# Filler matmuls on the tensor engine in two idle stretches: before the first attention scores and before the first expert rows

A Trainium2 kernel in raw Bass, reviewed for correctness before it was run.

## The reference

~~~python
import numpy as np
import jax
import jax.numpy as jnp
def _softmax(x, axis=-1):
    return jax.nn.softmax(x, axis=axis)
def _gelu(x):
    return jax.nn.gelu(x, approximate=True)
def _silu(x):
    return jax.nn.silu(x)
def _sigmoid(x):
    return jax.nn.sigmoid(x)
def _layernorm(x, axis=-1, eps=1e-05):
    m = jnp.mean(x, axis=axis, keepdims=True)
    v = jnp.var(x, axis=axis, keepdims=True)
    return (x - m) / jnp.sqrt(v + eps)
def _scatter_add(tgt, idx, src, axis=0):
    return tgt.at[idx].add(src)
def _segment_sum(src, seg, n):
    return jax.ops.segment_sum(src, seg, n)
kernel_name = 'mk_xattn_ffn_d2_seqx_r8_4cc5ed'
def setup_inputs(seed: int=0):
    np.random.seed(seed)
    _w = jnp.asarray
    def _rec_inputs():
        import jax
        import jax.numpy as jnp
        _rk = jax.random.key(seed)
        x = -0.0002928 + 1 * jax.random.normal(jax.random.fold_in(_rk, 1), (32, 128, 128), jnp.float32)
        _lenS = 128 - jax.random.randint(jax.random.fold_in(_rk, 7), (32,), 0, max(1, 128 // 4) + 1, jnp.int32)
        _lenS2 = 128 - jax.random.randint(jax.random.fold_in(_rk, 8), (32,), 0, max(1, 128 // 4) + 1, jnp.int32)
        _ctx_1024P = jax.random.normal(jax.random.fold_in(_rk, 11), (32, 16, 128), jnp.float32)
        _ctx_1024c = jax.random.dirichlet(jax.random.fold_in(_rk, 511), 0.3 * jnp.ones((16,), jnp.float32), (32, 128))
        _ctx_1024t = jnp.einsum('bsk,bkd->bsd', _ctx_1024c, _ctx_1024P)
        _ctx_1024t = _ctx_1024t * jax.lax.rsqrt(jnp.mean(jnp.square(_ctx_1024t)) + 1e-12) * 0.953939
        ctx_1024 = -1.39393e-06 + 0.999914 * (_ctx_1024t + 0.3 * jax.random.normal(jax.random.fold_in(_rk, 611), (32, 128, 128), jnp.float32))
        _validS = jnp.arange(128)[None, :] < _lenS[:, None]
        _validS2 = jnp.arange(128)[None, :] < _lenS2[:, None]
        _causal = jnp.tril(jnp.ones((128, 128), dtype=bool))
        mask_BxSxS2_ik1 = jnp.where(jnp.broadcast_to(_validS2[:, None, :], (32, 128, 128)), 1, 0).astype(jnp.int32)
        return (x, ctx_1024, mask_BxSxS2_ik1)
    x, ctx_1024, mask_BxSxS2_ik1 = _rec_inputs()
    def _L0_xattn_setup():
        import jax, jax.numpy as jnp
        import numpy as np
        import math
        D_MODEL = 128
        N_HEADS = 16
        D_K = D_MODEL // N_HEADS
        ROPE_BASE = 10000.0
        def rope_cos_sin(seq_len, d_k, base=ROPE_BASE, dtype=jnp.float32):
            inv_freq = 1.0 / base ** (jnp.arange(0, d_k, 2, dtype=dtype) / d_k)
            pos = jnp.arange(seq_len, dtype=dtype)
            freqs = jnp.outer(pos, inv_freq)
            return (jnp.cos(freqs), jnp.sin(freqs))
        def apply_rope(x, cos, sin):
            x1 = x[..., 0::2]
            x2 = x[..., 1::2]
            c = cos[None, None]
            s = sin[None, None]
            r1 = x1 * c - x2 * s
            r2 = x1 * s + x2 * c
            return jnp.stack([r1, r2], axis=-1).reshape(x.shape)
        key = jax.random.key(seed)
        ks = jax.random.split(key, 7)
        B, T = (2, 256)
        scale = 1.0 / math.sqrt(D_MODEL)
        return {'query': jax.random.normal(ks[0], (B, T, D_MODEL), jnp.float32), 'key': jax.random.normal(ks[1], (B, T, D_MODEL), jnp.float32), 'value': jax.random.normal(ks[2], (B, T, D_MODEL), jnp.float32), 'Wq': jax.random.normal(ks[3], (D_MODEL, D_MODEL), jnp.float32) * scale, 'Wk': jax.random.normal(ks[4], (D_MODEL, D_MODEL), jnp.float32) * scale, 'Wv': jax.random.normal(ks[5], (D_MODEL, D_MODEL), jnp.float32) * scale, 'Wo': jax.random.normal(ks[6], (D_MODEL, D_MODEL), jnp.float32) * scale}
    _L0_xattn_all = _L0_xattn_setup()
    _L0_xattn_in = {k: v for k, v in _L0_xattn_all.items() if k in ('Wq', 'Wk', 'Wv', 'Wo')}
    del _L0_xattn_all
    def _L0_ffn_setup():
        import jax, jax.numpy as jnp
        import numpy as np
        EPS = 1e-05
        def _quantize(W):
            gamma = jnp.mean(jnp.abs(W))
            return jnp.clip(jnp.round(W / (gamma + EPS)), -1.0, 1.0)
        key = jax.random.key(seed)
        k_x, k_w1, k_b1, k_w2, k_b2 = jax.random.split(key, 5)
        n_embd = 128
        d_ff = 4 * n_embd
        B, S = (4, 512)
        bound1 = 1.0 / np.sqrt(n_embd)
        bound2 = 1.0 / np.sqrt(d_ff)
        x = jax.random.normal(k_x, (B, S, n_embd), dtype=jnp.float32)
        W1 = jax.random.uniform(k_w1, (d_ff, n_embd), jnp.float32, -bound1, bound1)
        b1 = jax.random.uniform(k_b1, (d_ff,), jnp.float32, -bound1, bound1)
        W2 = jax.random.uniform(k_w2, (n_embd, d_ff), jnp.float32, -bound2, bound2)
        b2 = jax.random.uniform(k_b2, (n_embd,), jnp.float32, -bound2, bound2)
        return {'x': x, 'W1': W1, 'b1': b1, 'W2': W2, 'b2': b2}
    _L0_ffn_all = _L0_ffn_setup()
    _L0_ffn_in = {k: v for k, v in _L0_ffn_all.items() if k in ('W1', 'b1', 'W2', 'b2')}
    del _L0_ffn_all
    def _L1_xattn_setup():
        import jax, jax.numpy as jnp
        import numpy as np
        E = 128
        HQ = 16
        HK = 4
        D = E // HQ
        G = HQ // HK
        KVE = D * HK
        B = 2
        N = 256
        LN_EPS = 1e-05
        def _xavier(k, fan_out, fan_in):
            std = np.sqrt(2.0 / (fan_in + fan_out)).astype(np.float32)
            return jax.random.normal(k, (fan_out, fan_in), jnp.float32) * std
        key = jax.random.key(seed)
        ks = jax.random.split(key, 8)
        return {'query': jax.random.normal(ks[0], (B, N, E), jnp.float32), 'key': jax.random.normal(ks[1], (B, N, E), jnp.float32), 'value': jax.random.normal(ks[2], (B, N, E), jnp.float32), 'adj': jax.random.randint(ks[3], (B, N, N), 0, 2, jnp.int32), 'Wq': _xavier(ks[4], E, E), 'bq': jnp.zeros((E,), jnp.float32), 'Wk': _xavier(ks[5], KVE, E), 'bk': jnp.zeros((KVE,), jnp.float32), 'Wv': _xavier(ks[6], KVE, E), 'bv': jnp.zeros((KVE,), jnp.float32), 'Wo': _xavier(ks[7], E, E), 'bo': jnp.zeros((E,), jnp.float32), 'ln_g': jnp.ones((E,), jnp.float32), 'ln_b': jnp.zeros((E,), jnp.float32)}
    _L1_xattn_all = _L1_xattn_setup()
    _L1_xattn_in = {k: v for k, v in _L1_xattn_all.items() if k in ('Wq', 'bq', 'Wk', 'bk', 'Wv', 'bv', 'Wo', 'bo', 'ln_g', 'ln_b')}
    del _L1_xattn_all
    def _L1_ffn_setup():
        import jax, jax.numpy as jnp
        import numpy as np
        NUM_EXPERTS = 8
        IN_FEATURES = 128
        HIDDEN_FEATURES = 512
        GATE_DIM = 16
        EPS = 0.0001
        key = jax.random.key(seed)
        ks = jax.random.split(key, 7)
        hidden_states = jax.random.normal(ks[0], (1, 256, IN_FEATURES), dtype=jnp.float32)
        wg_red = jax.random.normal(ks[1], (GATE_DIM, IN_FEATURES), dtype=jnp.float32) * 0.02
        wg = jax.random.normal(ks[2], (NUM_EXPERTS, GATE_DIM), dtype=jnp.float32)
        w1 = jax.random.uniform(ks[3], (NUM_EXPERTS, IN_FEATURES, HIDDEN_FEATURES), dtype=jnp.float32)
        b1 = jax.random.uniform(ks[4], (NUM_EXPERTS, HIDDEN_FEATURES), dtype=jnp.float32)
        w2 = jax.random.uniform(ks[5], (NUM_EXPERTS, HIDDEN_FEATURES, IN_FEATURES), dtype=jnp.float32)
        b2 = jax.random.uniform(ks[6], (NUM_EXPERTS, IN_FEATURES), dtype=jnp.float32)
        return {'hidden_states': hidden_states, 'wg_red': wg_red, 'wg': wg, 'w1': w1, 'b1': b1, 'w2': w2, 'b2': b2}
    _L1_ffn_all = _L1_ffn_setup()
    _L1_ffn_in = {k: v for k, v in _L1_ffn_all.items() if k in ('wg_red', 'wg', 'w1', 'b1', 'w2', 'b2')}
    del _L1_ffn_all
    return {'x': x, 'ctx_1024': ctx_1024, 'mask_BxSxS2_ik1': mask_BxSxS2_ik1, 'L0_xattn_Wq': _L0_xattn_in['Wq'], 'L0_xattn_Wk': _L0_xattn_in['Wk'], 'L0_xattn_Wv': _L0_xattn_in['Wv'], 'L0_xattn_Wo': _L0_xattn_in['Wo'], 'L0_ffn_W1': _L0_ffn_in['W1'], 'L0_ffn_b1': _L0_ffn_in['b1'], 'L0_ffn_W2': _L0_ffn_in['W2'], 'L0_ffn_b2': _L0_ffn_in['b2'], 'L1_xattn_Wq': _L1_xattn_in['Wq'], 'L1_xattn_bq': _L1_xattn_in['bq'], 'L1_xattn_Wk': _L1_xattn_in['Wk'], 'L1_xattn_bk': _L1_xattn_in['bk'], 'L1_xattn_Wv': _L1_xattn_in['Wv'], 'L1_xattn_bv': _L1_xattn_in['bv'], 'L1_xattn_Wo': _L1_xattn_in['Wo'], 'L1_xattn_bo': _L1_xattn_in['bo'], 'L1_xattn_ln_g': _L1_xattn_in['ln_g'], 'L1_xattn_ln_b': _L1_xattn_in['ln_b'], 'L1_ffn_wg_red': _L1_ffn_in['wg_red'], 'L1_ffn_wg': _L1_ffn_in['wg'], 'L1_ffn_w1': _L1_ffn_in['w1'], 'L1_ffn_b1': _L1_ffn_in['b1'], 'L1_ffn_w2': _L1_ffn_in['w2'], 'L1_ffn_b2': _L1_ffn_in['b2']}
def reference(x, ctx_1024, mask_BxSxS2_ik1, L0_xattn_Wq, L0_xattn_Wk, L0_xattn_Wv, L0_xattn_Wo, L0_ffn_W1, L0_ffn_b1, L0_ffn_W2, L0_ffn_b2, L1_xattn_Wq, L1_xattn_bq, L1_xattn_Wk, L1_xattn_bk, L1_xattn_Wv, L1_xattn_bv, L1_xattn_Wo, L1_xattn_bo, L1_xattn_ln_g, L1_xattn_ln_b, L1_ffn_wg_red, L1_ffn_wg, L1_ffn_w1, L1_ffn_b1, L1_ffn_w2, L1_ffn_b2):
    import jax
    import jax.numpy as jnp
    def _L0_xattn_ref(query, key, value, Wq, Wk, Wv, Wo):
        import jax, jax.numpy as jnp
        import numpy as np
        import math
        D_MODEL = 128
        N_HEADS = 16
        D_K = D_MODEL // N_HEADS
        ROPE_BASE = 10000.0
        def rope_cos_sin(seq_len, d_k, base=ROPE_BASE, dtype=jnp.float32):
            inv_freq = 1.0 / base ** (jnp.arange(0, d_k, 2, dtype=dtype) / d_k)
            pos = jnp.arange(seq_len, dtype=dtype)
            freqs = jnp.outer(pos, inv_freq)
            return (jnp.cos(freqs), jnp.sin(freqs))
        def apply_rope(x, cos, sin):
            x1 = x[..., 0::2]
            x2 = x[..., 1::2]
            c = cos[None, None]
            s = sin[None, None]
            r1 = x1 * c - x2 * s
            r2 = x1 * s + x2 * c
            return jnp.stack([r1, r2], axis=-1).reshape(x.shape)
        B, Tq, _ = query.shape
        Tk = key.shape[1]
        Q = (query @ Wq.T).reshape(B, Tq, N_HEADS, D_K).transpose(0, 2, 1, 3)
        K = (key @ Wk.T).reshape(B, Tk, N_HEADS, D_K).transpose(0, 2, 1, 3)
        V = (value @ Wv.T).reshape(B, Tk, N_HEADS, D_K).transpose(0, 2, 1, 3)
        cos_q, sin_q = rope_cos_sin(Tq, D_K)
        cos_k, sin_k = rope_cos_sin(Tk, D_K)
        Q = apply_rope(Q, cos_q, sin_q)
        K = apply_rope(K, cos_k, sin_k)
        scores = jnp.einsum('bhqd,bhkd->bhqk', Q, K) / math.sqrt(D_K)
        attn = jax.nn.softmax(scores, axis=-1)
        out = jnp.einsum('bhqk,bhkd->bhqd', attn, V)
        out = out.transpose(0, 2, 1, 3).reshape(B, Tq, D_MODEL)
        return out @ Wo.T
    def _L0_ffn_ref(x, W1, b1, W2, b2):
        import jax, jax.numpy as jnp
        import numpy as np
        EPS = 1e-05
        def _quantize(W):
            gamma = jnp.mean(jnp.abs(W))
            return jnp.clip(jnp.round(W / (gamma + EPS)), -1.0, 1.0)
        Wq1 = _quantize(W1)
        Wq2 = _quantize(W2)
        h = jax.nn.relu(jnp.einsum('bsd,fd->bsf', x, Wq1) + b1)
        out = jnp.einsum('bsf,df->bsd', h, Wq2) + b2
        return out
    def _L1_xattn_ref(query, key, value, adj, Wq, bq, Wk, bk, Wv, bv, Wo, bo, ln_g, ln_b):
        import jax, jax.numpy as jnp
        import numpy as np
        E = 128
        HQ = 16
        HK = 4
        D = E // HQ
        G = HQ // HK
        KVE = D * HK
        B = 2
        N = 256
        LN_EPS = 1e-05
        def _xavier(k, fan_out, fan_in):
            std = np.sqrt(2.0 / (fan_in + fan_out)).astype(np.float32)
            return jax.random.normal(k, (fan_out, fan_in), jnp.float32) * std
        b, n, _ = query.shape
        q = query @ Wq.T + bq
        k = key @ Wk.T + bk
        v = value @ Wv.T + bv
        q = q.reshape(b, n, HQ, D).transpose(0, 2, 1, 3) / np.float32(np.sqrt(D))
        q = q.reshape(b, HK, G, n, D).transpose(0, 2, 1, 3, 4)
        k = k.reshape(b, n, HK, D).transpose(0, 2, 1, 3)
        v = v.reshape(b, n, HK, D).transpose(0, 2, 1, 3)
        sim = jnp.einsum('bghnd,bhsd->bghns', q, k)
        causal = jnp.tril(jnp.ones((n, n), bool))
        mask = causal[None, None, None, :, :] & (adj != 0)[:, None, None, :, :]
        neg = jnp.finfo(sim.dtype).min
        sim = jnp.where(mask, sim, neg)
        attn = jax.nn.softmax(sim, axis=-1)
        out = jnp.einsum('bghns,bhsd->bghnd', attn, v)
        out = out.transpose(0, 3, 2, 1, 4).reshape(b, n, E)
        mu = out.mean(-1, keepdims=True)
        var = jnp.mean(jnp.square(out - mu), -1, keepdims=True)
        out = (out - mu) / jnp.sqrt(var + LN_EPS) * ln_g + ln_b
        return out @ Wo.T + bo
    def _L1_ffn_ref(hidden_states, wg_red, wg, w1, b1, w2, b2):
        import jax, jax.numpy as jnp
        import numpy as np
        NUM_EXPERTS = 8
        IN_FEATURES = 128
        HIDDEN_FEATURES = 512
        GATE_DIM = 16
        EPS = 0.0001
        b, t, c = hidden_states.shape
        x = hidden_states.reshape(-1, c)
        xr = x @ wg_red.T
        wg_unit = wg / jnp.maximum(jnp.linalg.norm(wg, axis=1, keepdims=True), EPS)
        logits = xr @ wg_unit.T
        gates = jax.nn.softmax(logits, axis=1)
        indices_s = jnp.argmax(gates, axis=1)
        scores = jnp.max(gates, axis=1)
        E = wg.shape[0]
        out = jnp.zeros_like(x)
        for e in range(E):
            mask = (indices_s == e).astype(x.dtype)[:, None]
            h = jax.nn.gelu(x @ w1[e] + b1[e], approximate=False)
            out = out + mask * (h @ w2[e] + b2[e])
        out = out * scores[:, None]
        return out.reshape(b, t, c)
    x = x + _L0_xattn_ref(_layernorm(x, axis=-1), ctx_1024, ctx_1024, L0_xattn_Wq, L0_xattn_Wk, L0_xattn_Wv, L0_xattn_Wo)
    x = x + _L0_ffn_ref(_layernorm(x, axis=-1), L0_ffn_W1, L0_ffn_b1, L0_ffn_W2, L0_ffn_b2)
    x = x + _L1_xattn_ref(_layernorm(x, axis=-1), ctx_1024, ctx_1024, mask_BxSxS2_ik1, L1_xattn_Wq, L1_xattn_bq, L1_xattn_Wk, L1_xattn_bk, L1_xattn_Wv, L1_xattn_bv, L1_xattn_Wo, L1_xattn_bo, L1_xattn_ln_g, L1_xattn_ln_b)
    x = x + _L1_ffn_ref(_layernorm(x, axis=-1), L1_ffn_wg_red, L1_ffn_wg, L1_ffn_w1, L1_ffn_b1, L1_ffn_w2, L1_ffn_b2)
    return x
_drawn_inputs = setup_inputs
def setup_inputs(seed=0):
    import zlib
    import numpy as np
    out = dict(_drawn_inputs(seed))
    spreads = {'L1_xattn_bq': (0.0, 0.8),
     'L1_xattn_bk': (0.0, 0.8),
     'L1_xattn_bv': (0.0, 0.8),
     'L1_xattn_bo': (0.0, 0.8),
     'L1_xattn_ln_g': (1.0, 0.6),
     'L1_xattn_ln_b': (0.0, 0.8)}
    factors = {'L0_ffn_b1': 7.748,
     'L0_ffn_b2': 8.0,
     'L1_xattn_Wq': 8.0,
     'L1_xattn_Wk': 8.0,
     'L1_xattn_Wv': 5.888,
     'L1_xattn_Wo': 5.828,
     'L1_ffn_b1': 8.0,
     'L1_ffn_w2': 2.752,
     'L1_ffn_b2': 8.0}
    for name, (base, spread) in spreads.items():
        noise = np.random.default_rng([zlib.crc32(name.encode()), seed]).standard_normal(out[name].shape)
        drawn = base * np.exp(spread * noise) if base else spread * noise
        out[name] = jnp.asarray(drawn.astype(out[name].dtype))
    for name, factor in factors.items():
        out[name] = (out[name] * factor).astype(out[name].dtype)
    return out
~~~

## The kernel before

This version passed the check below.

Parts that the change does not touch are left out, as marked.

~~~python
from contextlib import ExitStack
from functools import partial
import numpy as np
import concourse.bass as bass
from concourse import mybir
ALU = mybir.AluOpType
ACT = mybir.ActivationFunctionType
AX = mybir.AxisListType
F32 = mybir.dt.float32
BF16 = mybir.dt.bfloat16
F16 = mybir.dt.float16
I32 = mybir.dt.int32
B, S, D = 32, 128, 128
HEADS, DK = 16, 8
KV1 = 4
FF = 512
FC = FF // 128
EXPERTS, GATE = 8, 16
QUARTERS = 4
HQ = HEADS // QUARTERS
PAIR = 2 * S
PAIRS = B // 2
BODY = 6
AHEAD = 8
START = -4
EARLY = 8
NB = (B - AHEAD) // BODY
QSLOT = (0, 0, 1, 0, 1, 2)
KSLOT = (0, 1, 0, 2, 1, 0)
SLOTS = len(QSLOT)
STRIDE = 8
MAXROW = SLOTS
TILE = 64
VW = DK + 1
VCOL = 32
HALF = VCOL // 2
GROUPS = ((0, 2), (2, 8), (8, 16), (16, 24), (24, 32))
SCALE = float(1.0 / np.sqrt(np.float32(DK)))
MASKED = -float(2.0 ** 100)
LN_EPS = 1e-5
RW = 2 * D + 4
SCORE_AT, TOKEN_AT = 2 * D, 2 * D + 1
TOKENS = B * S
BLOCKS = B + EXPERTS - 1
DUMMIES = BLOCKS - B
REGION = TOKENS + 128
TURNS = 3
LAST = B + 6
BIG_ROUND = 12582912.0
def build(nc, a, out):
    ctx = ExitStack()
    with ctx:
        def sb(name, shape, dt=F32):
            return ctx.enter_context(nc.sbuf_tensor(name, shape, dt))
        sems = {}
        def sem(name):
            if name not in sems:
                sems[name] = ctx.enter_context(nc.semaphore(name))
# ... lines 59 to 61 left out
        SCORE = ctx.enter_context(nc.psum_tensor("score", [128, 2, 512], F32))
        SCORET = ctx.enter_context(nc.psum_tensor("scoreT", [128, 2, 512], F32))
        bank = [SCORE[:, 0, :], SCORE[:, 1, :], SCORET[:, 0, :], SCORET[:, 1, :]]
        bank += [ctx.enter_context(nc.psum_tensor(f"bank{i}", [128, 512], F32)) for i in range(4, 8)]
        PVOUT = bank[4]
        MAXT = bank[7][:, 264:328].bitcast(BF16)
        XNT, VAL = bank[5][:, 0:PAIR], bank[5][:, PAIR:2 * PAIR]
        HEADED = bank[5][:, 0:HEADS * HALF]
        QK = bank[6]
        OUTT, OUTP, OUTX = bank[7][:, 0:128], bank[7][:, 136:264], bank[7][:, 128:264]
        SUMS, FOLD = bank[7][:, 328:330], bank[7][:, 376:512]
        RANKS = bank[4][:, 256:256 + 2 * EXPERTS]
        BASE = bank[6][:, PAIR:PAIR + 2 * EXPERTS]
        XR = sb("XR", [128, B, RW])
        X = XR[:, :, D:2 * D]
        LX = XR[:, :, D - EXPERTS:2 * D]
        LOGITS = XR[:, :, D - EXPERTS:D]
# ... lines 79 to 104 left out
        WGR = sb("WGR", [GATE, 128])
# ... lines 106 to 152 left out
        XA = [sb(f"XA{i}", [128, D])[:] for i in range(TURNS)]
        XB = [sb(f"XB{i}", [128, RW - D])[:] for i in range(TURNS)]
# ... lines 155 to 190 left out
        rows_d = nc.dram_tensor("expert_rows", [(EXPERTS + 1) * REGION, RW], F32, kind="Internal").ap()
# ... lines 192 to 214 left out
        X_CHUNKS = 4
        FIRST_LOADED, LOADED, EXPERTS_LOADED = 16 * len(first_loads), 16 * len(other_loads), 16 * len(expert_loads)
# ... lines 217 to 225 left out
        def run_early(step, p):
            if isinstance(p, int) and p >= PAIRS - EARLY:
                run(step, p - (PAIRS - EARLY) - AHEAD)
        def body_loop(eng, step, first=-AHEAD, before=None, end=B + 3):
            for t in range(first, BODY):
                if before and t in before:
# ... lines 232 to 267 left out
        def block_loop(eng, step, first, end):
            body["entered"] = False
            for j in range(first, 2 * TURNS):
                step(j, j % TURNS, j // TURNS + 1)
            body["entered"] = True
            with eng.Fori(1, BLOCKS // TURNS // 2) as i:
                for r in range(2 * TURNS):
                    step(i * (2 * TURNS) + r, r % TURNS, i * 2 + (r // TURNS + 1))
            body["entered"] = True
            for j in range(BLOCKS - TURNS, end):
                step(j, j % TURNS, j // TURNS + 1)
        block = ctx.enter_context(nc.Block())
        @block.sync
        def _(sp):
# ... lines 282 to 335 left out
            step = attention(0)
            for t in range(-AHEAD, START):
                run(step, t)
                if t == -AHEAD + 1:
# ... lines 340 to 344 left out
            sp.wait_ge(sem("zeros_set"), 1)
            body_loop(sp, step, START)
            for dst, src in expert_loads:
                sp.dma_start(dst, src).then_inc(sem("experts_loaded"), 16)
            sp.wait_ge(sem("zeros_set"), 1)
            sp.dma_start(rows_d[0:DUMMIES * 128, 0:2 * D].rearrange("(n p) w -> p n w", p=128),
                         zero.unsqueeze(1).broadcast_to([128, DUMMIES, 2 * D])).then_inc(sem("rows_blank"), 16)
            sp.dma_start(rows_d[0:DUMMIES * 128, 2 * D:RW], a["tails"][0:DUMMIES * 128]).then_inc(sem("rows_blank"), 16)
            sp.dma_start(blank[:, :, 2 * D:RW], a["tails"][DUMMIES * 128:].rearrange("(e p) w -> p e w", p=128)
                         ).then_inc(sem("tails_loaded"), 16)
            body_loop(sp, attention(1))
            sp.wait_ge(sem("tails_loaded"), 16)
            sp.wait_ge(sem("ends_ready"), 1)
            for e in range(EXPERTS // 2):
                row = sp.value_load(ends[0:1, e:e + 1], min_val=0, max_val=(EXPERTS + 1) * REGION - 128)
# ... lines 360 to 365 left out
            def load_x(j, r, row):
                sp.wait_ge(sem("b_y_ready"), count(j - TURNS + 1))
                sp.wait_ge(sem("b_numbered"), count(j - TURNS + 1))
                sp.dma_start(XB[r], rows_d[bass.ds(row, 128), D:RW]).then_inc(sem(f"xb_loaded{r}"), 16)
            sp.wait_ge(sem("expert_ready"), 1)
            sp.wait_ge(sem("rows_blank"), 16 * (2 + EXPERTS))
            sp.wait_ge(sem("scattered"), 16 * B)
# ... lines 373 to 385 left out
        def _(pe):
            pe.wait_ge(sem("first_loaded"), FIRST_LOADED)
            def quantize_sums():
                pe.wait_ge(sem("abs_summed"), 2)
                nc.tensor.matmul(SUMS, ones[:], qred[:], start=True, stop=True).then_inc(sem("abs_total"), 1)
            def attention(L):
                T0, P0 = L * B, L * PAIRS
                n_kv = (HEADS, KV1)[L]
                m = n_kv * DK
                NORM = (2, 4)[L]
                WQ, WK, WV, WO = ((W0[:, 0, :], W0[:, 2, :], W0[:, 4, :], W0[:, 5, :]) if L == 0 else
# ... lines 397 to 406 left out
                def project_q(k, half):
                    p = pair(k)
                    if is_pair(p) and half <= 1 - L:
# ... lines 410 to 415 left out
                        mm = nc.tensor.matmul(QK[:, half * PAIR:(half + 1) * PAIR], W0[:, 1, :] if half else WQ, xnT[:],
                                              start=True, stop=True)
                        if half == 1 - L:
                            mm.then_inc(sem("q_projected"), 1)
                def base_logits(k):
                    p = pair(k)
                    if is_pair(p):
# ... lines 423 to 426 left out
                        for i in range(2):
                            nc.tensor.matmul(BASE[:, i * EXPERTS:(i + 1) * EXPERTS], xnT[:, i * S:(i + 1) * S], Wc[:],
                                             start=True, stop=True)
                def project_k(k, half):
                    p, b = pair(k), turn(k)
                    if is_pair(p) and half <= 1 - L:
# ... lines 433 to 439 left out
                        mm = nc.tensor.matmul(QK[:, half * PAIR:(half + 1) * PAIR], W0[:, 3, :] if half else WK, ctxT[b][:],
                                              start=True, stop=True)
                        if half == 1 - L:
                            mm.then_inc(sem("k_projected"), 1)
                def project_v(k, t):
                    p, b = pair(k), turn(k)
                    if is_pair(p):
# ... lines 447 to 450 left out
                        for h in range(2):
                            o = VAL[:, h * 128:h * 128 + m]
                            mm = nc.tensor.matmul(o, ctxT[b][:, h * S:(h + 1) * S], WV, start=True, stop=True)
                        mm.then_inc(sem("v_projected"), 1)
                def masks(out, of_stationary, of_moving):
                    for r in range(2):
                        nc.tensor.matmul(out[:, r, :].rearrange("p (h n) -> p h n", h=HQ), of_stationary,
                                         of_moving.unsqueeze(1).broadcast_to([128, HQ, 128]),
                                         start=True, stop=False, skip_group_check=True)
                def scores(t, half, k):
                    if not is_batch(t):
# ... lines 462 to 468 left out
                    if L:
                        masks(SCORE, negI[:], mask[:, k % BODY, :])
                    for i in range(HQ):
                        h = half * HQ + i
                        kv = h if L == 0 else half
                        for r in range(2):
                            rows = slice(r * TILE, (r + 1) * TILE)
                            mm = nc.tensor.matmul(SCORE[:, r, i * 128:(i + 1) * 128], Qs[pb][rows, h, tb * S:(tb + 1) * S],
                                                  Ks[pb][rows, kv, tb * S:(tb + 1) * S],
                                                  start=(L == 0), stop=True, skip_group_check=bool(L))
                    mm.then_inc(sem("scores_ready"), 1)
                def scoresT(t, half, k):
# ... lines 481 to 486 left out
                    if L:
                        masks(SCORET, mask[:, k % BODY, :], negI[:])
                        for r in range(2):
                            rows = slice(r * TILE, (r + 1) * TILE)
                            mm = nc.tensor.matmul(SCORET[:, r, :].rearrange("p (h q) -> p h q", h=HQ),
                                                  Ks[pb][rows, half, tb * S:(tb + 1) * S],
                                                  Qs[pb][rows, half * HQ:(half + 1) * HQ, tb * S:(tb + 1) * S],
                                                  start=False, stop=True, skip_group_check=True)
                    else:
                        for i in range(HQ):
                            h = half * HQ + i
                            for r in range(2):
                                rows = slice(r * TILE, (r + 1) * TILE)
                                mm = nc.tensor.matmul(SCORET[:, r, i * 128:(i + 1) * 128], Ks[pb][rows, h, tb * S:(tb + 1) * S],
                                                      Qs[pb][rows, h, tb * S:(tb + 1) * S], start=True, stop=True)
                    mm.then_inc(sem("scoresT_ready"), 1)
                def pairs_before(p):
# ... lines 504 to 507 left out
                def pv(t, half, k):
# ... lines 509 to 516 left out
                    for r in range(2):
                        c = half * 2 + r
                        for i in range(HQ):
                            at = (packed_head(c, i) if L == 0 else c) * VCOL - r * HALF
                            mm = nc.tensor.matmul(PVOUT[VCOL * i:VCOL * (i + 1), half * 128:(half + 1) * 128],
# ... lines 522 to 535 left out
                def max_transpose(t):
                    if not isinstance(t, int) or t - 3 <= B:
                        pe.wait_ge(sem("attn_added"), count((t + T0) - 3))
                    if is_batch(t):
# ... lines 540 to 543 left out
                        nc.tensor.transpose(MAXT, negp[:].rearrange("p r d h -> p (r d h)"),
                                            eyeb[:]).then_inc(sem("negmax_transposed"), 1)
                def out_transpose(t):
                    if is_batch(t):
# ... lines 548 to 550 left out
                def out_project(t):
                    if is_batch(t):
                        if is_batch(t + 3):
                            pe.wait_ge(sem("negmaxT_ready"), t + T0 + 4)
                        pe.wait_ge(sem("outT_ready"), t + T0 + 1)
                        mm = nc.tensor.matmul(OUTX if L else OUTP, oT[:], WO, start=True, stop=True)
                        mm.then_inc(sem("out_projected"), 1)
                def ranks(k):
                    u, b = pair(k), turn(k)
                    if is_pair(u):
                        pe.wait_ge(sem("chosen_ready"), u + 1)
                        pe.wait_ge(sem("ranks_read"), count(u))
                        nc.tensor.matmul(RANKS, before[:], chosen[:, b, :, :].rearrange("p t e -> p (t e)"),
                                         start=True, stop=False, skip_group_check=True)
                        nc.tensor.matmul(RANKS[:, EXPERTS:], onesh[:], chosen[:, b, 0, :],
                                         start=False, stop=False, skip_group_check=True)
                        nc.tensor.matmul(RANKS.rearrange("p (t e) -> p t e", e=EXPERTS), onesh[:],
                                         sums[:, b:b + 1, :].broadcast_to([128, 2, EXPERTS]),
                                         start=False, stop=True, skip_group_check=True).then_inc(sem("ranked"), 1)
                def project(j, half):
                    if j % 2 == 0:
# ... lines 572 to 596 left out
            def ffn(early):
                def transposes(p, b):
                    if is_pair(p):
                        pe.wait_ge(sem("f_xn_ready"), 2 * p + 2)
                        pe.wait_ge(sem("f_xnT_ready"), count(p - 1))
                        for h in range(2):
                            mm = nc.tensor.transpose(bank[b][:, h * S:(h + 1) * S], fxn[:, b, h, :], eye[:])
                        mm.then_inc(sem("f_transposed"), 1)
                def up(p, b):
                    if is_pair(p):
                        pe.wait_ge(sem("f_xnT_ready"), p + 1)
                        for c in range(FC):
                            if c % 2 == 0:
                                pe.wait_ge(sem("f_relu"), count(FC * (p - 1) + c + 2))
                            mm = nc.tensor.matmul(bank[2 + c // 2][:, c % 2 * PAIR:(c % 2 + 1) * PAIR], F1[:, c * 128:(c + 1) * 128],
                                                  fxnT[:, b, :], start=True, stop=True)
                            if c % 2 == 1:
                                mm.then_inc(sem("f_up"), 1)
                def down(p, b):
                    pe.wait_ge(sem("f_relu"), FC * (p + 1))
                    for h in range(2):
                        pe.wait_ge(sem("f_added"), count(2 * p + h - 1))
                        for c in range(FC):
                            mm = nc.tensor.matmul(bank[(4, 7)[h]][:, 0:128], hT[:, b, c, h * S:(h + 1) * S], F2[:, c, :],
                                                  start=(c == 0), stop=(c == FC - 1))
                        mm.then_inc(sem("f_down"), 1)
                def step(p, b):
                    transposes(p + 2, b)
                    up(p + 1, 1 - b)
                    down(p, b)
                    run_early(early, p)
                def first_transposes():
                    pe.wait_ge(sem("maxima"), 2 * B)
                    transposes(0, 0)
                    transposes(1, 1)
                def first_up():
                    pe.wait_ge(sem("exp_done"), 2 * B)
                    pe.wait_ge(sem("quantized"), 2)
                    up(0, 0)
                def rest():
                    pe.wait_ge(sem("ln_folded"), 3)
                    pe.wait_ge(sem("attn_added"), B)
                    pair_loop(pe, step)
                    pe.wait_ge(sem("f_added"), 2 * PAIRS)
                return first_transposes, first_up, rest
            def counts():
                pe.wait_ge(sem("summed"), 2 * PAIRS)
                nc.tensor.matmul(bank[6][:, 0:EXPERTS], onesh[:], sums[:, PAIRS % TURNS, :], start=True, stop=True
                                 ).then_inc(sem("counted"), 1)
            def experts():
                def step(j, r, turn):
                    n1, n2 = (r + 1) % TURNS, (r + 2) % TURNS
                    if not isinstance(j, int) or j + 2 < BLOCKS:
                        pe.wait_ge(sem(f"xa_loaded{n2}"), 16 * (turn + (r + 2) // TURNS))
                        pe.wait_ge(sem("b_xT_ready"), count(j + 2))
                        nc.tensor.transpose(bank[0][:, 0:128], XA[n2], eye[:]).then_inc(sem("b_transposed"), 1)
                    if not isinstance(j, int) or 0 <= j + 1 < BLOCKS:
                        if isinstance(j, int) and j + 2 >= BLOCKS:
                            pe.wait_ge(sem("b_xT_ready"), j + 2)
                        pe.wait_ge(sem("b_picked"), count(j + 2))
                        for c in range(FC):
                            mm = nc.tensor.matmul(bank[1 + n1][:, c * 128:(c + 1) * 128], W1e[n1][:, c * 128:(c + 1) * 128], bxT[n1],
                                                  start=True, stop=True)
                        mm.then_inc(sem("b_up"), 1)
                    if not isinstance(j, int) or 0 <= j < BLOCKS:
                        e = pe.value_load(expert[0:1, bass.ds(j, 1)], min_val=0, max_val=EXPERTS - 1)
                        pe.wait_ge(sem("b_y_ready"), count(j + 1 - TURNS))
                        nc.tensor.matmul(bank[4 + r][:, 0:D], thrice[:], bpieces[:, bass.ds(e, 1), :].rearrange("p o n -> p (o n)"),
                                         start=True, stop=False)
                        pe.wait_ge(sem("b_gelu"), count(j + 1))
                        for c in range(FC):
                            mm = nc.tensor.matmul(bank[4 + r][:, 0:D], bhT[r][:, c * 128:(c + 1) * 128],
                                                  M2[:, bass.ds(e, 1), c:c + 1, :].rearrange("p o c n -> p (o c n)"),
                                                  start=False, stop=(c == FC - 1))
                        mm.then_inc(sem("b_down"), 1)
                pe.wait_ge(sem("biases_cut"), 1)
                block_loop(pe, step, -2, BLOCKS)
            step = attention(0)
            for t in range(-AHEAD, START):
                run(step, t)
            pe.wait_ge(sem("weights_loaded"), LOADED)
            def gate_turn():
                pe.wait_ge(sem("gate_unit"), 5)
                nc.tensor.transpose(FOLD[0:GATE, 0:EXPERTS], wgs[:, 1, :], eye[0:EXPERTS, 0:EXPERTS]).then_inc(sem("gate_T"), 1)
            def gate_through():
                pe.wait_ge(sem("gate_unitT"), 1)
                nc.tensor.matmul(FOLD[:, 0:EXPERTS], WGR[:], wgT[:], start=True, stop=True).then_inc(sem("gate_joined"), 1)
            def gate_sums():
                pe.wait_ge(sem("gate_plain"), 1)
                nc.tensor.matmul(FOLD[:, 0:EXPERTS], ones[:], Wcp[:], start=True, stop=True).then_inc(sem("gate_total"), 1)
            def gate_of_output():
                pe.wait_ge(sem("gate_centred"), 1)
                nc.tensor.matmul(FOLD[:, 0:EXPERTS], W1OT[:], Wc[:], start=True, stop=True).then_inc(sem("gate_output"), 1)
            def bias_through():
                pe.wait_ge(sem("ln_scaled"), 4)
                nc.tensor.matmul(FOLD, lnb[:], W1X[:], start=True, stop=False, skip_group_check=True)
                nc.tensor.matmul(FOLD[:, 0:EXPERTS], bob[:], Wc[:], start=False, stop=True, skip_group_check=True
                                 ).then_inc(sem("ln_summed"), 1)
            def column_sums():
                nc.tensor.matmul(FOLD, ones[:], W1G[:], start=True, stop=True).then_inc(sem("ln_summed"), 1)
            def sums_and_transposes():
                column_sums()
                first_transposes()
            early = attention(1)
            first_transposes, first_up, rest = ffn(early)
            body_loop(pe, step, START, {B - 7: quantize_sums, B - 5: gate_turn, B - 4: gate_through, B - 3: gate_sums,
                                        B - 2: gate_of_output, B - 1: bias_through, B: sums_and_transposes, B + 1: first_up})
            rest()
            body_loop(pe, early, EARLY - AHEAD, {B + 4: counts}, LAST)
            experts()
        @block.scalar
        def _(act):
            act.wait_ge(sem("ones_set"), 1)
            nc.scalar.activation(warm[:], ones[:, 0:1], ACT.Exp).then_inc(sem("warm"), 1)
            def attention(L):
                T0, P0 = L * B, L * PAIRS
                def evac_xnT(k):
                    p = pair(k)
                    if is_pair(p):
                        act.wait_ge(sem("xn_transposed"), p + P0 + 1)
                        act.wait_ge(sem("q_projected"), count(p + P0))
                        nc.scalar.copy(xnT[:], XNT).then_inc(sem("xnT_ready"), 1)
                def whole(k, which):
                    p = pair(k)
                    if is_pair(p):
                        nm = "qk"[which]
                        act.wait_ge(sem(f"{nm}_projected"), p + P0 + 1)
                        act.wait_ge(sem(f"{nm}_pieces"), count(3 * (p + P0)))
                        nc.scalar.activation(full[which][:], QK[:, 0:PAIR], ACT.Identity, bias=cols[:, which:which + 1]
                                             ).then_inc(sem(f"{nm}_full"), 1)
                def high(k, which):
                    p = pair(k)
                    if is_pair(p):
                        nm = "qk"[which]
                        act.wait_ge(sem(f"{nm}_full"), p + P0 + 1)
                        act.wait_ge(sem(f"stacked{L}{turn(k)}"), count(16 * (SLOTS + 1) * (turns(k) - 1)))
                        nc.scalar.copy(pieces[turn(k)][:, 3 * which, :], full[which][:]).then_inc(sem(f"{nm}_high"), 1)
                def values(k):
                    p = pair(k)
                    if is_pair(p):
                        n_kv = (HEADS, KV1)[L]
                        src = VAL.rearrange("p (b n) -> p b n", b=2)[:, :, 0:n_kv * DK]
                        j = k % BODY
                        act.wait_ge(sem("v_projected"), p + P0 + 1)
                        act.wait_ge(sem("pv_done"), count(4 * (p + P0) - 8))
                        nc.scalar.copy(Vc[:, j:j + 2, 0:n_kv * VCOL].rearrange("p b (h e) -> p b h e", e=VCOL)[:, :, :, 0:DK],
                                       src.rearrange("p b (h d) -> p b h d", d=DK)).then_inc(sem("v_ready"), 1)
                def exps(t, half):
                    if is_batch(t):
                        act.wait_ge(sem("scoresT_ready"), 2 * (t + T0) + half + 1)
                        act.wait_ge(sem("pv_done"), count(2 * (t + T0) + half - 1))
                        nc.scalar.activation(P32[:, half * 2:half * 2 + 2, :], SCORET[:], ACT.Exp, scale=SCALE).then_inc(sem("exp_done"), 1)
                def evac_outs(t):
                    if is_batch(t):
                        act.wait_ge(sem("pv_done"), 2 * (t + T0) + 2)
# ... lines 752 to 819 left out
            def ffn(early):
                def evac_xnT(p, b):
                    if is_pair(p):
                        act.wait_ge(sem("f_transposed"), p + 1)
                        act.wait_ge(sem("f_up"), count(2 * (p - 1)))
                        nc.scalar.copy(fxnT[:, b, :], bank[b][:, 0:PAIR]).then_inc(sem("f_xnT_ready"), 1)
                def relus(p, b):
                    if is_pair(p):
                        for c in range(FC):
                            act.wait_ge(sem("f_up"), 2 * p + c // 2 + 1)
                            act.wait_ge(sem("f_down"), count(2 * (p - 1)))
                            nc.scalar.activation(hT[:, b, c, :], bank[2 + c // 2][:, c % 2 * PAIR:(c % 2 + 1) * PAIR], ACT.Relu,
                                                 bias=F1b[:, c:c + 1]).then_inc(sem("f_relu"), 1)
                def step(p, b):
# ... lines 834 to 843 left out
            def experts():
                def step(j, r, turn):
                    n1, n2 = (r + 1) % TURNS, (r + 2) % TURNS
                    if not isinstance(j, int) or j + 2 < BLOCKS:
                        act.wait_ge(sem("b_transposed"), count(j + 3))
                        nc.scalar.copy(bxT[n2], bank[0][:, 0:128]).then_inc(sem("b_xT_ready"), 1)
                    if not isinstance(j, int) or 0 <= j + 1 < BLOCKS:
                        act.wait_ge(sem("b_up"), count(j + 2))
                        for c in range(FC):
                            ins = nc.scalar.activation(bhT[n1][:, c * 128:(c + 1) * 128], bank[1 + n1][:, c * 128:(c + 1) * 128],
                                                       ACT.Gelu, bias=b1e[n1][:, c:c + 1])
                        ins.then_inc(sem("b_gelu"), 1)
                nc.scalar.activation(warm[:], ones[:, 0:1], ACT.Gelu).then_inc(sem("warm"), 1)
                block_loop(act, step, -2, BLOCKS)
            step = attention(0)
            for t in range(-AHEAD, START):
                run(step, t)
                if t == -AHEAD + 2:
# ... lines 862 to 865 left out
            first_evacs, rest = ffn(early)
            body_loop(act, step, START, {B + 1: first_evacs})
            rest()
            body_loop(act, early, EARLY - AHEAD, None, LAST)
            act.wait_ge(sem("tails_loaded"), 16)
            act.wait_ge(sem("ends_ready"), 1)
            for e in range(EXPERTS // 2, EXPERTS):
                row = act.value_load(ends[0:1, e:e + 1], min_val=0, max_val=(EXPERTS + 1) * REGION - 128)
# ... lines 874 to 876 left out
        def _(pool):
# ... lines 878 to 892 left out
            def x_shift(name, tiles, n, index):
                nc.gpsimd.tensor_tensor(xsd[:, tiles], xmv[:, tiles, 1], powers[:, 5:6].broadcast_to([128, n]), ALU.add
                                        ).then_inc(sem(name + "_rstd"), 1)
                pool.wait_ge(sem(name + "_rstd"), 3 * index + 1)
                nc.gpsimd.tensor_tensor(xrs[:, tiles], xsd[:, tiles], powers[:, 0:1].broadcast_to([128, n]), ALU.pow
                                        ).then_inc(sem(name + "_rstd"), 1)
                pool.wait_ge(sem(name + "_rstd"), 3 * index + 2)
# ... lines 900 to 909 left out
            def attention(L):
# ... lines 911 to 948 left out
                def add_bias(k):
                    p = pair(k)
                    if is_pair(p):
                        pool.wait_ge(sem("xn_ready"), 2 * (p + P0) + 2)
                        pool.wait_ge(sem("base_read"), p + 1)
                        x = LX[:, 2 * p:2 * p + 2, :]
                        nc.gpsimd.tensor_tensor(x, x, bias1[:].unsqueeze(1).broadcast_to([128, 2, EXPERTS + 128]), ALU.add
                                                ).then_inc(sem("x_biased"), 1)
                def mean_rstd(u):
# ... lines 958 to 994 left out
            for i in range(2):
                nc.gpsimd.memset(Qs[i], 0.0).then_inc(sem("stacks_cleared"), 1)
            for t in range(-AHEAD, START):
                run(step, t)
            early = attention(1)
# ... lines 1000 to 1002 left out
            def ffn_bias(p):
                if is_pair(p):
                    pool.wait_ge(sem("f_xn_ready"), 2 * p + 2)
                    x = X[:, 2 * p:2 * p + 2, :] if isinstance(p, int) else X[:, bass.ds(p * 2, 2), :]
                    nc.gpsimd.tensor_tensor(x, x, rowsb[:, 2:3, :].broadcast_to([128, 2, 128]), ALU.add).then_inc(sem("f_biased"), 1)
            def ffn_step(p, b):
                ffn_rstd(p + 4, b)
# ... lines 1010 to 1015 left out
            def gate_norm():
                pool.wait_ge(sem("gate_unit"), 2)
                nc.gpsimd.tensor_tensor(wgn[:, 1:2], wgn[:, 0:1], powers[0:EXPERTS, 4:5], ALU.pow).then_inc(sem("gate_norm"), 1)
            body_loop(pool, step, START, {-3: partial(x_group, 2), -2: partial(x_group, 3), -1: partial(x_group, 4),
                                          B - 7: gate_norm,
                                          B - 1: partial(ffn_rstd, 0, 0), B: partial(ffn_rstd, 1, 1),
# ... lines 1022 to 1045 left out
        def _(dve):
# ... lines 1047 to 1069 left out
            def attention(L):
                T0, P0 = L * B, L * PAIRS
                n_kv = (HEADS, KV1)[L]
                NORM = (2, 4)[L]
# ... lines 1074 to 1077 left out
                def rotate(k, which):
# ... lines 1079 to 1084 left out
                    for tab, dst, off in ((cosT, rotA, 0), (sinT, rotB, PAIR)):
                        ins = nc.vector.tensor_tensor(
                            dst[which][:].rearrange("p (b s) -> p b s", b=2),
                            QK[:, off:off + PAIR].rearrange("p (b s) -> p b s", b=2),
                            tab[:].unsqueeze(1).broadcast_to([128, 2, 128]), ALU.mult)
                        ins.then_inc(sem(f"{nm}_rotated"), 1)
                def values(k):
# ... lines 1092 to 1110 left out
                def maxima(t, half, k):
                    if is_batch(t):
                        dve.wait_ge(sem("scores_ready"), 2 * (t + T0) + half + 1)
                        dve.wait_ge(sem("negmax_split"), count(4 * (t + T0) - 4))
                        nc.vector.tensor_reduce(negmax[:, k % 2, :, half * HQ:(half + 1) * HQ],
                                                SCORE[:].rearrange("p r (h k) -> p r h k", h=HQ),
                                                AX.X, ALU.max, negate=True).then_inc(sem("maxima"), 1)
                headed = HEADED.rearrange("p (h e) -> p h e", e=HALF)
                def denominators(t):
# ... lines 1120 to 1122 left out
                def norm_out(t):
                    if is_batch(t):
                        dve.wait_ge(sem("out_transposed"), count(t + T0))
                        dve.wait_ge(sem(f"out_norm{L}"), NORM * t + 1)
                        nc.vector.tensor_tensor(onorm[:].rearrange("p (h d) -> p h d", d=DK), headed[:, :, 0:DK],
                                                rden[:].unsqueeze(2).broadcast_to([128, HEADS, DK]), ALU.mult).then_inc(sem(f"out_norm{L}"), 1)
                def out_stats(t, k):
                    if is_batch(t):
# ... lines 1131 to 1149 left out
                def base_values(k):
                    p = pair(k)
                    if is_pair(p):
# ... lines 1153 to 1156 left out
                        nc.vector.tensor_tensor(LOGITS[:, tiles, :], BASE.rearrange("p (t e) -> p t e", e=EXPERTS),
                                                xsd[:, tiles].unsqueeze(2).broadcast_to([128, 2, EXPERTS]), ALU.mult).then_inc(sem("base_read"), 1)
                def tile_stats(t):
                    if is_batch(t):
# ... lines 1161 to 1164 left out
                def choose(u):
# ... lines 1166 to 1168 left out
                    dve.wait_ge(sem("attn_added"), 2 * u + 2 + T0)
                    nc.vector.tensor_reduce(top[:, 0, tiles], LOGITS[:, tiles, :], AX.X, ALU.max, negate=True).then_inc(sem("topped"), 1)
                    dve.wait_ge(sem("m_stats"), 2 * u + 2)
                    nc.vector.bn_aggr(mmv[:, 2 * u, :], mstats[:, 2 * u, :]).then_inc(sem("m_aggregated"), 1)
# ... lines 1173 to 1241 left out
            def ffn(early):
# ... lines 1243 to 1253 left out
                def add(p):
                    dve.wait_ge(sem("f_biased"), p + 1)
                    for h in range(2):
                        dve.wait_ge(sem("f_down"), 2 * p + h + 1)
                        x = x_of(p)(h)
                        nc.vector.tensor_tensor(x, x, bank[(4, 7)[h]][:, 0:128], ALU.add).then_inc(sem("f_added"), 1)
                def x_stats(p):
                    dve.wait_ge(sem("f_added"), 2 * p + 2)
# ... lines 1262 to 1282 left out
            def end_rows():
                dve.wait_ge(sem("counted"), 1)
                nc.vector.tensor_scalar(ends[:], bank[6][0:1, 0:EXPERTS], 0.0, None, ALU.add).then_inc(sem("ends_ready"), 1)
            def table():
                c = bank[6][:, 0:EXPERTS]
# ... lines 1288 to 1297 left out
                nc.vector.tensor_tensor(past[:, 0], blk[:].unsqueeze(2).broadcast_to(over),
                                        first[0:1, 0, 1:EXPERTS + 1].unsqueeze(1).broadcast_to(over), ALU.is_ge).then_inc(sem("placing"), 1)
                nc.vector.scalar_tensor_tensor(first[0:1, 2, 0:EXPERTS], rank[0:1, :], float(REGION), zero[0:1, 0:EXPERTS],
                                               ALU.mult, ALU.add).then_inc(sem("placing"), 1)
# ... lines 1302 to 1308 left out
                dve.wait_ge(sem("placing"), 10)
                nc.vector.tensor_tensor(past[:, 1], past[:, 0], steps[:].unsqueeze(1).broadcast_to(over), ALU.mult).then_inc(sem("placing"), 1)
                dve.wait_ge(sem("placing"), 11)
                nc.vector.tensor_reduce(place[:, 1, :], past[:, 1], AX.X, ALU.add).then_inc(sem("placing"), 1)
                dve.wait_ge(sem("placing"), 12)
                nc.vector.scalar_tensor_tensor(place[:, 2, :], blk[:], 128.0, place[:, 1, :], ALU.mult, ALU.add).then_inc(sem("placing"), 1)
                dve.wait_ge(sem("placing"), 13)
                nc.vector.tensor_scalar(base[:], place[:, 2, :], float(EXPERTS * REGION), None, ALU.add).then_inc(sem("expert_ready"), 1)
            def bias_ones():
                nc.vector.memset(thrice[:], 0.0).then_inc(sem("bias_cut"), 1)
# ... lines 1319 to 1338 left out
            def experts():
                def step(j, r, turn):
# ... lines 1341 to 1345 left out
                    if not isinstance(j, int) or 0 <= j < BLOCKS:
# ... lines 1347 to 1349 left out
                        nc.vector.scalar_tensor_tensor(by[r][:, 0:D], bank[4 + r][:, 0:D], XB[r][:, SCORE_AT - D:SCORE_AT - D + 1],
                                                       XB[r][:, 0:D], ALU.mult, ALU.add).then_inc(sem("b_y_ready"), 1)
                dve.wait_ge(sem("expert_ready"), 1)
                dve.wait_ge(sem("experts_loaded"), EXPERTS_LOADED)
                block_loop(dve, step, -2, BLOCKS)
# ... lines 1355 to 1378 left out
            FW = (F1[:], F2[:].rearrange("p c n -> p (c n)"))
            def sum_weights():
                dve.wait_ge(sem("weights_loaded"), LOADED)
                for i, w in enumerate(FW):
                    nc.vector.tensor_reduce(qred[:, i:i + 1], w, AX.X, ALU.add, apply_absolute_value=True).then_inc(sem("abs_summed"), 1)
            def mean_abs():
                dve.wait_ge(sem("abs_total"), 1)
# ... lines 1386 to 1474 left out
def kernel(**inputs):
# ... lines 1476 to 1518 left out
    for name, v in arrays.items():
        v = np.ascontiguousarray(v)
        feeds[f"in_{name}"] = v
        aps[name] = nc.dram_tensor(f"in_{name}", v.shape, mybir.dt.from_np(v.dtype), kind="ExternalInput").ap()
    out = nc.dram_tensor("out_0", (TOKENS + (DUMMIES + EXPERTS) * 128, D), F32, kind="ExternalOutput").ap()
# ... lines 1524 to 1527 left out
~~~

## The change

The tensor engine's clock drops after a few microseconds of idleness, so the matmuls that follow a wait run slowly. The change fills two known waits with bf16 identity matmuls whose results nobody uses. One fill comes while the first pair's split K pieces are being stacked, the other while the expert row table is computed and the first rows are fetched. The fillers write PSUM banks that are free at those moments, and existing semaphores decide when each burst starts.

~~~diff
--- before.py
+++ after.py
@@ -642,8 +642,20 @@
             def counts():
                 pe.wait_ge(sem("summed"), 2 * PAIRS)
                 nc.tensor.matmul(bank[6][:, 0:EXPERTS], onesh[:], sums[:, PAIRS % TURNS, :], start=True, stop=True
                                  ).then_inc(sem("counted"), 1)
+            def keep_clock(target, n):
+                for _ in range(n):
+                    nc.tensor.matmul(target.rearrange("p (h n) -> p h n", h=HQ), eyeb[:],
+                                     eyeb[:].unsqueeze(1).broadcast_to([128, HQ, 128]), start=True, stop=True)
+            def until_first_scores():
+                pe.wait_ge(sem("k_pieces"), 3)
+                keep_clock(bank[1], 14)
+            def until_first_rows():
+                pe.wait_ge(sem("ends_ready"), 1)
+                keep_clock(bank[7], 8)
+                pe.wait_ge(sem("expert_ready"), 1)
+                keep_clock(bank[7], 20)
             def experts():
                 def step(j, r, turn):
                     n1, n2 = (r + 1) % TURNS, (r + 2) % TURNS
                     if not isinstance(j, int) or j + 2 < BLOCKS:
@@ -698,12 +710,13 @@
                 column_sums()
                 first_transposes()
             early = attention(1)
             first_transposes, first_up, rest = ffn(early)
-            body_loop(pe, step, START, {B - 7: quantize_sums, B - 5: gate_turn, B - 4: gate_through, B - 3: gate_sums,
+            body_loop(pe, step, START, {-2: until_first_scores, B - 7: quantize_sums, B - 5: gate_turn, B - 4: gate_through, B - 3: gate_sums,
                                         B - 2: gate_of_output, B - 1: bias_through, B: sums_and_transposes, B + 1: first_up})
             rest()
             body_loop(pe, early, EARLY - AHEAD, {B + 4: counts}, LAST)
+            until_first_rows()
             experts()
         @block.scalar
         def _(act):
             act.wait_ge(sem("ones_set"), 1)
~~~

## The check

The check is the build for the chip, then a run in the instruction-level simulator with its race detector on. The run must end, and the outputs must be finite and agree with the reference within bounds. The ways it can end:

A. it passes
B. a data race: two accesses to the same memory (SBUF, PSUM or DRAM) that nothing orders, a PSUM bank conflict among them
C. a semaphore race: a wait that different increments can meet, or an increment or clear that is not ordered with a wait and can change what the wait sees
D. deadlock or hang: instructions wait on each other for ever, whether the build finds the cycle, the simulator stops, or the run times out
E. NaN or inf turns up in an output or on the way
F. wrong values: finite, but they differ from the reference by more than the check allows
G. a read of memory that was never written or still holds another tile's data, or an access out of bounds
H. the build refuses the kernel: no space, an operand or instruction that the hardware rules do not allow, or a check of the builder such as low-precision accumulation
I. the chip stops the program with an error

## The review, before the run

**Bank 1, first burst.** `keep_clock(bank[1], 14)` writes `SCORE[:, 1, :]` before step -2.
- The next visible writer is `scores`, also on PE. For layer 0 it uses `start=True`, so it overwrites every column it later exposes.
- The reader, `maxima`, waits on `scores_ready`, which is raised by the last score matmul, after the fillers in PE order.
- The FFN's `transposes` into `bank[b]` come only at step B.
- No visible code reads or writes bank 1 before the first scores. Safe.

**Bank 7, second burst.** This bank holds OUTT, OUTP/OUTX, MAXT, SUMS and FOLD, and is one of the two FFN `down` banks. Each earlier reader must be finished.
- FFN adds: `rest` ends with `pe.wait_ge(sem("f_added"), 2 * PAIRS)`.
- OUTT: `out_project` waits `outT_ready` at `t + T0 + 1` for every batch.
- MAXT: `out_project` at t = B-4 waits `negmaxT_ready` for T0 + B, which is the last one.
- OUTX: `choose` waits `attn_added` up to `2 * u + 2 + T0`, which is T0 + 32 at u = 15. That feeds `chosen_ready`, `ranked`, `summed`, `counted` and then `ends_ready`, on which PE waits before it writes.
- The experts use bank 0, banks 1 to 3 (`bank[1 + n1]`) and banks 4 to 6 (`bank[4 + r]`). Bank 7 stays free.
- While PE fills bank 7, the DVE `table` reads bank 6, so there is no bank conflict.

**Accumulation state.** Every filler is `start=True, stop=True`. The Trainium skill's PSUM page says such a start clears written-bits over the whole bank in the touched quadrants. No group is open in bank 1 or bank 7 at either point, so nothing is lost.

**Operands.** `eyeb` serves as identity for the bf16 `MAXT` transpose, so it is [128, 128] bf16. The broadcast moving operand and the `p (h n) -> p h n` output repeat the form in `masks`: 4 × 128 = 512 fp32 columns, exactly one bank. The fill of `eyeb` is not shown. PE has waited on `first_loaded` and `weights_loaded` by step START. If an engine casts it instead, the late `k_pieces` wait probably orders that write, because the chain passes through the engines that prepare the first pair.

**Semaphores.** No increments are added. `k_pieces` gets three per pair, as `count(3 * (p + P0))` in `whole` shows, so 3 means pair 0 is complete. `ends_ready` and `expert_ready` are one-shot and already waited at 1 elsewhere. No new increment or clear can race.

**Deadlock, second burst.** `ends_ready` needs `counted`, which PE issues at B + 4, inside the loop that ends at LAST = B + 6. `expert_ready` comes from `table`, whose visible inputs are bank 6 and constants. The DVE block loop comes after it. Nothing visible on that path needs the PE block loop.

**Deadlock, first burst.** PE now stops before step -2 until pair 0's K pieces exist. This holds if PE issues `project_k` for pair 0 by step -3, and if no producer first needs PE work from step -2. The offsets are not shown. Stacking by DMA must still follow the pieces and precede the first scores, with steps running from -8, so an early projection is very likely. If the first scores come in step -2, the new wait is weaker than the one already there.

**Build.** `bank[1]` is an access pattern, but `bank[7]` is a raw `psum_tensor` handle. `target.rearrange` is called on it without `[:]`, while the visible code slices handles first. The call must exist on handles; it probably does.

**Numerics.** Filler results are never consumed.

Least trust: the `k_pieces` wait at step -2, closely followed by `rearrange` on the bank 7 handle.

Chances: A 0.71, B 0.06, C 0.02, D 0.08, E 0.01, F 0.02, G 0.02, H 0.07, I 0.01.

Forecast: A

## The result

The version passed the check.

## An earlier try

An earlier version of this change failed with a semaphore race:

~~~text
SemaphoreRace: PE (I-1132) waits for semaphore $112 stacked00 >= 16, which can be met by SP (I-87) (incremented it to 16) and also by SP (I-90) (incremented it to 32): on hardware the wait may pass after either.
~~~

From that version to this one:

~~~diff
--- before.py
+++ after.py
@@ -643,27 +643,24 @@
                 pe.wait_ge(sem("summed"), 2 * PAIRS)
                 nc.tensor.matmul(bank[6][:, 0:EXPERTS], onesh[:], sums[:, PAIRS % TURNS, :], start=True, stop=True
                                  ).then_inc(sem("counted"), 1)
             def keep_clock(target, n):
                 for _ in range(n):
                     nc.tensor.matmul(target.rearrange("p (h n) -> p h n", h=HQ), eyeb[:],
                                      eyeb[:].unsqueeze(1).broadcast_to([128, HQ, 128]), start=True, stop=True)
             def until_first_scores():
                 pe.wait_ge(sem("k_pieces"), 3)
-                keep_clock(bank[1], 6)
-                for i in range(1, SLOTS + 1):
-                    pe.wait_ge(sem(f"stacked{0}{0}"), 16 * i)
-                    keep_clock(bank[1], 3)
+                keep_clock(bank[1], 14)
             def until_first_rows():
-                keep_clock(bank[7], 4)
-                for i in range(B - 4, B + 1):
-                    pe.wait_ge(sem("scattered"), 16 * i)
-                    keep_clock(bank[7], 12 if i == B else 4)
+                pe.wait_ge(sem("ends_ready"), 1)
+                keep_clock(bank[7], 8)
+                pe.wait_ge(sem("expert_ready"), 1)
+                keep_clock(bank[7], 20)
             def experts():
                 def step(j, r, turn):
                     n1, n2 = (r + 1) % TURNS, (r + 2) % TURNS
                     if not isinstance(j, int) or j + 2 < BLOCKS:
                         pe.wait_ge(sem(f"xa_loaded{n2}"), 16 * (turn + (r + 2) // TURNS))
                         pe.wait_ge(sem("b_xT_ready"), count(j + 2))
                         nc.tensor.transpose(bank[0][:, 0:128], XA[n2], eye[:]).then_inc(sem("b_transposed"), 1)
                     if not isinstance(j, int) or 0 <= j + 1 < BLOCKS:
                         if isinstance(j, int) and j + 2 >= BLOCKS:
~~~

## Which parts matter

Each of these was run through the same check:

- the change without its part at lines 702 to 702 (from `body_loop(pe, step, START, {B - 7: quantize_sums, B - 5: gate_turn, B `) of the kernel before: passed the check
- the change without its part at lines 706 to 706 (from `experts()`) of the kernel before: passed the check

## Why

**The waits.** The earlier try decides what mattered most. It paced the first burst with `pe.wait_ge(sem(f"stacked{0}{0}"), 16 * i)` for i from 1 to `SLOTS`, that is 16 to 96. The check refused it: `stacked00 >= 16` could be met by one SP increment to 16 and also by another to 32.

The unchanged line `count(16 * (SLOTS + 1) * (turns(k) - 1))` shows that one turn puts 16 × 7 = 112 on that semaphore. Every value in the loop was therefore a partial count of several transfers. The Trainium skill's page "DMA: Bandwidth & Descriptors" says why this is unsafe to read. When transfers in flight share a semaphore, early completions of a later one can fill the count before an earlier one has landed.

The fillers read only `eyeb`, so no stacked data was consumed behind those waits. The wait itself was still ambiguous, and that was enough to fail.

The passing version uses values that stand for a finished stage. `k_pieces` at 3 is the first pair's full count, in the convention of `count(3 * (p + P0))` in `whole`. `ends_ready` and `expert_ready` are waited for at 1, as other engines already do, and each visible increment is a single `then_inc(..., 1)` on DVE.

**Bank 1.** The fillers and the first layer 0 scores are all written by PE, in program order. Layer 0 scores use `start=(L == 0)`, so filler results are overwritten. `maxima` waits for `scores_ready`, raised after the last of those matmuls.

**Bank 7.** `rest` ends on `f_added` at `2 * PAIRS`, which covers the FFN use. `choose` for u = 15 waits for `attn_added` at 32 + T0, the last output of layer 1. PE itself waits for `summed` at `2 * PAIRS` in `counts`, at B + 4, before the second burst begins. The expert phase uses bank 0, banks 1 to 3 through `bank[1 + n1]`, and banks 4 to 6 through `bank[4 + r]`.

Bank 6 would have been a bad target. `table` takes `c = bank[6][:, 0:EXPERTS]`. Its call is not shown, but if it follows `end_rows`, as the definitions do, a filler there after `ends_ready` could overwrite or collide with that read (not run).

**No deadlock.** In PE order, `counts` comes first, then the wait for `ends_ready`, then the wait for `expert_ready`, then `experts()`. DVE raises `expert_ready` at the end of `table`, ahead of its own block loop, which stands behind `dve.wait_ge(sem("expert_ready"), 1)`. The first burst needs the first pair's K projection to come earlier in PE order than step -2. The offsets are left out, and the pass settles it. The same wait placed ahead of that projection would hang (not run).

**Parts left out.** The change passes without the first burst's call and also without the second's. Neither burst props up the other, and neither is needed for correct results.

**Not settled.** The second loop of the earlier try waited for `scattered` at 16 × 28 up to 16 × 32. The first four are partial counts; the last is the total that SP also waits for. The printed report names only `stacked00`, and the `scattered` loop was not run alone. No timing is shown, so whether the bursts help is open too.

## On a chip

The pass says nothing about whether 14 and 28 filler matmuls keep the array at full clock. The Trainium skill's page "TensorE: Matmul & The Clock Gate" describes a free-running window of about 3.4 µs, so the result depends on where the real waits fall, and no run shown measured them. The argument that bank 7 is idle during the second burst rests on waits and program order in the code and does not depend on timing.

## The review in hindsight

The forecast was right. The deciding steps were tracing bank 7's readers through `attn_added` to `ends_ready`, listing the banks of the expert phase, and reading 3 as the full count of `k_pieces` for one pair.

There is one real flaw, in the semaphore paragraph: "No increments are added" leading to "No new increment or clear can race." A new wait alone can make a semaphore race, when its value lies between increments that nothing orders. The earlier try also added no increments and failed in just that way. What clears this version is that its values do not lie between such increments: GpSimd alone raises `k_pieces`, in its own order, and the two one-shot flags are waited for at 1.

The doubt about `rearrange` on the bare `bank[7]` handle did not come true. The one about the wait at step -2 was reasonable with the offsets left out.

## What to carry to other kernels

When a change adds waits but no increments, still check each value against the increments that can reach it. A partial count on a semaphore shared by several transfers in flight can be refused even if the work behind the wait reads none of their data. Pace such work on a one-shot flag or on a count that closes a stage, and check that no increment of a later stage can help to meet that count. For scratch writes to PSUM, list the bank's last reader and next writer, and rule out banks that another engine still reads or writes at that moment.
